# A change to a kernel

A Trainium2 kernel in raw Bass. Each change is traced through the code before it is run; then its result is given, and at the end why.

## The inputs

From the reference program:

~~~python
kernel_name = 'mk_prb_d1_jaxref_r8_7a434a'
_drawn_inputs = setup_inputs
def setup_inputs(seed: int=0):
    np.random.seed(seed)
    _w = jnp.asarray
    def _L0_attn_setup():
        import jax, jax.numpy as jnp
        import numpy as np
        B, N, D = (8, 128, 512)
        H = 8
        HEAD_DIM = D // H
        E = HEAD_DIM // H
        key = jax.random.key(seed)
        ks = jax.random.split(key, 7)
        s = 0.02
        return {'x': jax.random.normal(ks[0], (B, N, D), dtype=jnp.float32), 'Wqk_w': jax.random.normal(ks[1], (2 * HEAD_DIM, D), dtype=jnp.float32) * s, 'Wqk_b': jnp.zeros((2 * HEAD_DIM,), dtype=jnp.float32), 'Wv_w': jax.random.normal(ks[2], (HEAD_DIM, D), dtype=jnp.float32) * s, 'Wv_b': jnp.zeros((HEAD_DIM,), dtype=jnp.float32), 'Wo_w': jax.random.normal(ks[3], (D, HEAD_DIM), dtype=jnp.float32) * s, 'Wo_b': jnp.zeros((D,), dtype=jnp.float32)}
    _L0_attn_in = _L0_attn_setup()
    def _L0_ffn_setup():
        import jax, jax.numpy as jnp
        import numpy as np
        TOP_K = 2
        key = jax.random.key(seed)
        k0, k1, k2 = jax.random.split(key, 3)
        B, S, D, H, E = (4, 256, 512, 512, 8)
        sc = 1.0 / np.sqrt(D).astype(np.float32)
        x = jax.random.normal(k0, (B, S, D), dtype=jnp.float32)
        W_gate = jax.random.normal(k1, (D, E), dtype=jnp.float32) * sc
        b_gate = jnp.zeros((E,), dtype=jnp.float32)
        W_e = jax.random.normal(k2, (E, D, H), dtype=jnp.float32) * sc
        b_e = jnp.zeros((E, H), dtype=jnp.float32)
        return {'x': x, 'W_gate': W_gate, 'b_gate': b_gate, 'W_e': W_e, 'b_e': b_e}
    _L0_ffn_in = _L0_ffn_setup()
    _d = {'L0_attn_x': _L0_attn_in['x'], 'L0_attn_Wqk_w': _L0_attn_in['Wqk_w'], 'L0_attn_Wqk_b': _L0_attn_in['Wqk_b'], 'L0_attn_Wv_w': _L0_attn_in['Wv_w'], 'L0_attn_Wv_b': _L0_attn_in['Wv_b'], 'L0_attn_Wo_w': _L0_attn_in['Wo_w'], 'L0_attn_Wo_b': _L0_attn_in['Wo_b'], 'L0_ffn_W_gate': _L0_ffn_in['W_gate'], 'L0_ffn_b_gate': _L0_ffn_in['b_gate'], 'L0_ffn_W_e': _L0_ffn_in['W_e'], 'L0_ffn_b_e': _L0_ffn_in['b_e']}
    _x0 = _d['L0_attn_x']
    _d['L0_attn_x'] = jax.random.normal(jax.random.fold_in(jax.random.key(seed), 1), (4, 512, 512), dtype=_x0.dtype)
    del _x0
    return _d
def setup_inputs(seed=0):
    import zlib
    import numpy as np
    out = dict(_drawn_inputs(seed))
    spreads = {'L0_attn_Wqk_b': (0.0, 0.8),
     'L0_attn_Wv_b': (0.0, 0.8),
     'L0_attn_Wo_b': (0.0, 0.1),
     'L0_ffn_b_gate': (0.0, 0.1),
     'L0_ffn_b_e': (0.0, 0.1)}
    factors = {'L0_attn_Wqk_w': 8.0, 'L0_attn_Wv_w': 8.0, 'L0_attn_Wo_w': 8.0}
    for name, (base, spread) in spreads.items():
        noise = np.random.default_rng([zlib.crc32(name.encode()), seed]).standard_normal(out[name].shape)
        drawn = base * np.exp(spread * noise) if base else spread * noise
        out[name] = jnp.asarray(drawn.astype(out[name].dtype))
    for name, factor in factors.items():
        out[name] = (out[name] * factor).astype(out[name].dtype)
    return out
~~~

## The kernel

This version passes the check below. Parts that the changes do not touch are left out, as marked.

~~~python
from contextlib import ExitStack
import concourse.bass as bass
from concourse import mybir
F32 = mybir.dt.float32
F32R = mybir.dt.float32r
BF16 = mybir.dt.bfloat16
I32 = mybir.dt.int32
U32 = mybir.dt.uint32
ALU = mybir.AluOpType
ACT = mybir.ActivationFunctionType
AX = mybir.AxisListType
P = 128
B, N, D = 4, 512, 512
T = B * N
NT = T // P
KC = D // P
H, HE = 8, 8
HD = H * HE
G = 2
HG = H // G
NE, F = 8, 512
QT = N // P
NS = (2 * T + NE * (P - 1)) // P
NSE = NS + NS % 2
NC = 2 * NT
EPS = 1e-5
BY_128 = 1.5 * 2.0 ** 30
VC = HE + 1
V0 = 2 * HD
GC = V0 + H * VC
PW = GC + NE
RI = 6
RW = 5
RING = 3
GROUPS = ((0, 2), (2, 4), (4, 6), (6, 8), (8, 12), (12, 16))
# ... lines 36 to 45 left out
K_LAY, Q_LAY = (0, 1, 1, 1), (0, 2, 0, 2)
FREE_0, FREE_1 = NT, 2 * NT
SCORES_AT = 6, 22
assert SCORES_AT[0] + H * QT // 2 <= SCORES_AT[1] and SCORES_AT[1] + H * QT // 2 <= NS
FIRST_HALF, HALVES = 2, 48
UNREAD = 0
def attention_and_experts(nc, x, wqk, bqk, wv, bv, wo, bo, wg, bg, we, be, out):
    x_rows = x.rearrange("b n d -> (b n) d")
    out_rows = out.rearrange("b n d -> (b n) d")
    xn_dram = nc.dram_tensor("xn_rows", (T, D), F32).ap()
    y_dram = nc.dram_tensor("expert_rows", (NS * P, F), F32).ap()
    ctx = ExitStack()
    with ctx:
        def sb(name, shape, dt, where=ctx):
            return where.enter_context(nc.sbuf_tensor(name, shape, dt))
        def sem(name):
            return ctx.enter_context(nc.semaphore(name))
        ident = sb("ident", [P, P], F32)
        before = sb("before", [P, P], BF16)
# ... lines 65 to 69 left out
        bias_o = sb("bias_o", [P, D], F32)
        wo_hi = sb("wo_hi", [P, D], F32R)
        wo_lo = sb("wo_lo", [P, D], F32R)
        proj = sb("proj", [P, NT, PW], F32)
        slots_i = sb("slots_i", [P, 2, NT], I32)
# ... lines 75 to 85 stand in the diff
        rows_era.close()
        rout = ExitStack()
        hot_tile = sb("hot_tile", [P, NC, NSE], F32, rout)
        slot_p = sb("slot_p", [P, 2, NT, NE], F32, rout)
# ... lines 90 to 94 left out
        te_cmp = sb("te_cmp", [P, NS, NE], F32, rout)
        te_f = sb("te_f", [P, NS], F32, rout)
        slot_q = sb("slot_q", [P, 2, NC], F32, rout)
        rout.close()
        sb("row_in_place", [P, RI, D], F32)
        turned_era = ExitStack()
        t_hi = sb("t_hi", [P, 2, D], F32R, turned_era)
        t_lo = sb("t_lo", [P, 2, D], F32R, turned_era)
        turned_era.close()
        hot_row = sb("hot_row", [P, 3, 4, P], F32R)
        hot_val = sb("hot_val", [P, 3, 4, NSE], F32R)
        sb("hot_gap", [P, 4 * D - 12 * P - 12 * NSE], F32)
        sub = ExitStack()
# ... lines 108 to 113 left out
        bias_v = sb("bias_v", [P, HD], F32, sub)
        sub.close()
        lay_0 = sb("lay_0", [P, QT, G * P], F32)
        k_t0 = sb("k_t0", [P, G, N], F32R)
        q_t0 = sb("q_t0", [P, G, N], F32R)
        era = ExitStack()
        bias_e = sb("bias_e", [P, NE, F], F32, era)
# ... lines 121 to 131 stand in the diff
        q_t1 = sb("q_t1", [P, G, N], F32R)
        k_t2 = sb("k_t2", [P, G, N], F32R)
        q_t2 = sb("q_t2", [P, G, N], F32R)
        k_t3 = sb("k_t3", [P, G, N], F32R)
        q_t3 = sb("q_t3", [P, G, N], F32R)
# ... lines 137 to 142 stand in the diff
        ps_l = ctx.enter_context(nc.psum_tensor("ps_l", [P, 4, 512], F32))
        ps_r = ctx.enter_context(nc.psum_tensor("ps_r", [P, RING, 512], F32))
        ps_o = ctx.enter_context(nc.psum_tensor("ps_o", [P, 512], F32))
        ps_y, ps_t = ps_l[:, 0:2, :], ps_l[:, 2:4, :]
# ... lines 147 to 186 left out
        y_made = sem("y_made")
# ... lines 188 to 190 left out
        k_laid = [sem(f"k_laid{b}") for b in range(B)]
        q_laid = [sem(f"q_laid{b}") for b in range(B)]
        misc_filled = sem("misc_filled")
        freed_by_act = sem("freed_by_act")
        freed_by_dve = sem("freed_by_dve")
        scores_ready = sem("scores_ready")
        max_laid = sem("max_laid")
# ... lines 198 to 203 stand in the diff
        ya_in = [sem(f"ya_in{i}") for i in range(NT)]
        yb_in = [sem(f"yb_in{i}") for i in range(NT)]
        y_relu = sem("y_relu")
# ... lines 207 to 218 stand in the diff
                    35: [("q", 2, 0), ("q", 2, 1)]}.get(n, [])
        def batch_scores(b, first, count):
            return [("score", b, HG * (a // (HG * QT)) + a % HG, a // HG % QT) for a in range(first, first + count)]
        def tile_scores(n):
            for b in range(2):
                k = n - SCORES_AT[b]
                if 0 <= k < H * QT // 2 and k % 2 == 0:
                    return batch_scores(b, 2 * k, HG)
            return []
        def tile_maxima(n):
            for b in range(2):
                k = n - SCORES_AT[b]
                if 0 <= k < H * QT // 2:
                    return batch_scores(b, 2 * k, 2)
            return []
        def spread_scores():
            halves = [[] for t in range(2 * 2 * HG * B)]
            left = [("score", b, g * HG + j, i) for b in range(2, B) for g in range(G) for i in range(QT) for j in range(HG)]
            for k in range(HALVES):
                t = FIRST_HALF + k
                for n in range(2 * H * QT * k // HALVES, 2 * H * QT * (k + 1) // HALVES):
                    taken = [item[2] % HG for item in halves[t]] + [2 * (t % 2), 2 * (t % 2) + 1]
                    item = [item for item in left if item[2] % HG not in taken][0]
                    left.remove(item)
                    halves[t].append(item)
            return halves
        half_scores = spread_scores()
        TAIL = ("o", 0), ("o", 1), ("turn", 0), ("out", 0), ("out", 1), ("turn", 1), ("out", 2), ("out", 3)
        ring = [("k", 0, 0), ("k", 0, 1), ("q", 0, 0), ("q", 0, 1)]
        for n in range(NS):
            ring += tile_scores(n) + tile_jobs(n)
        for b in range(B):
# ... lines 251 to 253 left out
        in_tiles = 4 + sum(len(tile_scores(n) + tile_jobs(n)) for n in range(NS))
        in_bank = {item: n % (RING + 1) if n < in_tiles else (n - in_tiles) % RING for n, item in enumerate(ring)}
        user_before = {item: [other for other in ring[:n] if in_bank[other] == in_bank[item]][-1:] for n, item in enumerate(ring)}
        KEPT = ("k", "q", "max", "turn")
# ... lines 258 to 261 left out
        group_scores = {(b, g): [item for item in ring if item[0] == "score" and item[1] == b and item[2] // HG == g] for b in range(B) for g in range(G)}
        def ring_bank(item):
            return ps_r[:, in_bank[item], :] if in_bank[item] < RING else ps_o[:]
        def wait_kept(eng, item):
            if item[0] in KEPT:
                eng.wait_ge(freed_by_act, act_no[item] + 1)
            else:
                eng.wait_ge(freed_by_dve, dve_no[item] + 1)
# ... lines 270 to 272 left out
        def wait_filled(eng, job):
            eng.wait_ge(misc_filled, misc_no[job] + 1)
        def wait_tail(eng, kind, part):
            eng.wait_ge(misc_filled, len(misc_no) + TAIL.index((kind, part)) + 1)
        def logit_pair(half):
            return (ps_t, ps_y)[half]
        def tail_bank(i):
            return (ps_l[:, 2, :], ps_l[:, 3, :], ps_r[:, 2, :], ps_o[:])[i]
# ... lines 281 to 299 left out
        def lay_out(eng, step, steps, b, which):
            s, first, hi_at, lo_at, laid = ((0, 0.0, (2, 10), 18, q_laid[b]) if which == "q" else
                                            (1, 1.0, (2, 18), 10, k_laid[b]))
            exact = proj[:, QT * b:QT * (b + 1), 0:2 * HD].rearrange("p i (h e s) -> p i h e s", e=HE, s=2)[:, :, :, :, s]
            heads = lay[(Q_LAY if which == "q" else K_LAY)[b]][:].rearrange("p i (h c) -> p i h c", c=32)
            for at in hi_at:
                eng.tensor_copy(heads[:, :, :, at:at + HE].bitcast(F32R), exact).then_inc(step, 1)
            eng.memset(heads[:, :, :, 0:2], first).then_inc(step, 1)
            steps[0] += 3
            eng.wait_ge(step, steps[0])
            eng.tensor_tensor(heads[:, :, :, lo_at:lo_at + HE], exact, heads[:, :, :, hi_at[0]:hi_at[0] + HE],
                              ALU.subtract).then_inc(laid, 1)
        block = ctx.enter_context(nc.Block())
        @block.sync
        def _(sp):
# ... lines 315 to 347 left out
            sp.dma_start(bias_e[:], be.rearrange("(a e) h -> a e h", a=1).to_broadcast([P, NE, F])).then_inc(bias_e_in, 16)
# ... lines 349 to 353 left out
            def store(i):
                if i < NT - QT:
                    wait_kept(sp, ("out", i // QT, i % QT))
                else:
                    sp.wait_ge(res_made, i - (NT - QT) + 1)
                sp.dma_start(out_rows[i * P:(i + 1) * P, :], res[:, i % 4, :]).then_inc(res_out[i % 4], 16)
            sp.wait_ge(y_made, NS)
# ... lines 361 to 367 left out
        def _(pool):
            steps = [0]
            def link(ins):
                steps[0] += 1
                ins.then_inc(pool_step, 1)
                pool.wait_ge(pool_step, steps[0])
# ... lines 374 to 387 left out
            def root(g):
                ts = slice(*GROUPS[g])
                pool.wait_ge(var_ready, g + 1)
                link(pool.tensor_scalar(small[:, 0, ts], mv[:, ts, 1], EPS, None, ALU.add))
                pool.tensor_tensor(small[:, 2, ts], small[:, 0, ts], small[:, 4, ts], ALU.pow).then_inc(root_ready, 1)
            def pool_scales(g):
                ts = slice(*GROUPS[g])
                mean, d, r, a, s = mv[:, ts, 0], small[:, 0, ts], small[:, 2, ts], small[:, 1, ts], small[:, 3, ts]
                pool.wait_ge(var_ready, g + 1)
                link(pool.tensor_scalar(d, mv[:, ts, 1], EPS, None, ALU.add))
                link(pool.tensor_tensor(r, d, small[:, 4, ts], ALU.pow))
                link(pool.tensor_tensor(a, r, d, ALU.mult))
                link(pool.tensor_tensor(d, a, r, ALU.mult))
                link(pool.tensor_scalar(a, d, 0.5, -1.5, ALU.mult, ALU.add))
                link(pool.tensor_tensor(s, a, r, ALU.mult))
                pool.tensor_tensor(small[:, 6, ts], mean, s, ALU.mult).then_inc(norm_ready, 1)
                pool.tensor_scalar(small[:, 5, ts], s, -1.0, None, ALU.mult).then_inc(norm_ready, 1)
            def low_half(c):
# ... lines 406 to 408 left out
                cs = slice(2 * half, 2 * half + 2)
                pool.tensor_tensor(w_split[:, e, 1, cs, :], w_split[:, e, 1, cs, :].bitcast(F32), w_split[:, e, 0, cs, :].bitcast(F32),
                                   ALU.subtract).then_inc(w_lo_made, 1)
            for w in (wp_hi, wp_lo):
                pool.memset(v_columns(w[:])[:, :, :, HE].bitcast(F32), 0.0).then_inc(sums_ready, 1)
            pool.memset(bias_p[:, V0:GC].rearrange("p (h e) -> p h e", e=VC)[:, :, HE], float(HD) ** 0.5).then_inc(sums_ready, 1)
            link(pool.memset(small[:, 4, :], -0.5))
# ... lines 416 to 418 left out
            pool.tensor_copy(bias_p[:, V0:GC].rearrange("p (h e) -> p h e", e=VC)[:, :, 0:HE],
                             bias_v[:].rearrange("p (h e) -> p h e", e=HE)).then_inc(sums_ready, 1)
# ... lines 421 to 433 left out
            pool.tensor_scalar(bias_o[:], bias_o[:], 0.5, None, ALU.mult).then_inc(half_bias, 1)
# ... lines 435 to 443 left out
                pool.indirect_dma_start(row_in[:, n % RI, :], None, xn_dram,
                                        bass.IndirectOffsetOnAxis(ap=gather_i[:, n:n + 1], axis=0)).then_inc(rows_in[n % RI], 16)
            for n in range(RI):
                if n == 3:
# ... lines 448 to 454 stand in the diff
                    gather(n + RI)
                if n == FREE_0 - 1:
                    pool.wait_ge(y_made, FREE_0)
                    link(pool.memset(lay_1[:], 0.0))
# ... lines 459 to 467 left out
                    lay_out(pool, pool_step, steps, 2, "q")
                if n == 36:
                    wait_filled(pool, ("k", 2, 1))
# ... lines 471 to 476 stand in the diff
                pool.wait_ge(before_it[i], 16)
                pool.indirect_dma_start(acc[:, i, :], None, y_dram,
# ... lines 479 to 484 stand in the diff
                    add_rows(i - 2, 1, ya_in, yb_in)
        @block.scalar
        def _(act):
            def row(ap):
                return ap.rearrange("(a d) -> a d", a=1).to_broadcast([P, ap.shape[0]])
            act.dma_start(weight_buf(0), wqk).then_inc(weights_in, 16)
            act.dma_start(weight_buf(1)[0:HD], wv).then_inc(weights_in, 16)
            act.dma_start(gate_w[:], wg.rearrange("(c p) e -> p c e", p=P)).then_inc(gate_in, 16)
            act.dma_start(bias_p[:, 0:2 * HD], row(bqk)).then_inc(biases_in, 16)
            act.dma_start(bias_v[:], row(bv)).then_inc(biases_in, 16)
            act.dma_start(bias_p[:, GC:PW], row(bg)).then_inc(biases_in, 16)
            wo_src = wo.rearrange("(c p) k -> p c k", p=P)
            wo_dst = weight_buf(2).rearrange("p (c k) -> p c k", c=KC)
            act.dma_start(wo_dst[:, :, 0:HD], wo_src).then_inc(wo_in, 16)
            act.dma_start(wo_dst[:, :, HD:2 * HD], wo_src).then_inc(wo_in, 16)
            act.dma_start(bias_o[:], row(bo)).then_inc(bias_o_in, 16)
            act.wait_ge(consts_ready, 2)
            act.activation(small[:, 7, 0:1], eps_t[:], ACT.Exp)
            def split_w(c):
# ... lines 504 to 508 left out
                act.activation(w_split[:, e, 0, 2 * half:2 * half + 2, :], w_split[:, e, 1, 2 * half:2 * half + 2, :].bitcast(F32),
                               ACT.Copy).then_inc(w_hi_made, 1)
            def hi(i):
# ... lines 512 to 514 left out
                act.activation(t_hi[:, i % 2, :], ps_t[:, i % 2, :], ACT.Copy).then_inc(hi_made, 1)
            for i in range(NT):
# ... lines 517 to 521 left out
                act.activation(row_mid[:, i % 4, :], x_buf(i), ACT.Identity,
                               bias=small[:, 6, i:i + 1], scale=small[:, 5, i:i + 1]).then_inc(xn_made, 1)
                if i == 0:
                    act.wait_ge(weights_turned, 1)
                    act.activation(wp_hi[:, :, 0:V0], wp_ps[:, :, 0:V0], ACT.Copy).then_inc(weights_split, 1)
                    act.activation(v_columns(wp_hi[:])[:, :, :, 0:HE], wp_ps[:, :, V0:3 * HD].rearrange("p c (h e) -> p c h e", e=HE),
                                   ACT.Copy).then_inc(weights_split, 1)
                    act.wait_ge(gate_in, 16)
                    act.activation(wp_hi[:, :, GC:PW], gate_w[:], ACT.Copy).then_inc(weights_split, 1)
                if i >= 1:
                    hi(i - 1)
                if i == 4:
                    act.wait_ge(weights_turned, 2)
                    act.activation(wo_hi[:], ps_r[:, 2, :], ACT.Copy).then_inc(weights_split, 1)
# ... lines 536 to 540 left out
            act.activation(ramp_ps, ramp[:], ACT.Copy).then_inc(ramp_ready, 1)
            act.activation(lower_ps, lower[:], ACT.Copy).then_inc(ramp_ready, 1)
# ... lines 543 to 545 left out
            tiles = hot_tile[:].rearrange("p (r i) n -> p r i n", r=2)
            for i in range(NT):
# ... lines 548 to 550 left out
                act.activation(hot_val[:, g % 3].rearrange("p (r k) n -> p r k n", r=2)[:, :, k, :], tiles[:, :, i, :],
                               ACT.Copy, scale=token_f[:, i:i + 1]).then_inc(values_hot, 1)
            for c in range(NW + 4, NW + 6):
                split_w(c)
            def rows_high(n):
                act.wait_ge(rows_turned, n + 1)
                if n >= 2:
                    act.wait_ge(y_made, n - 1)
                act.activation(t_hi[:, n % 2, :], ps_t[:, n % 2, :], ACT.Copy).then_inc(rows_hi, 1)
# ... lines 560 to 562 left out
            def keep(kind, b, g):
                job = (kind, b, g)
                wait_filled(act, job)
                if kind == "k":
                    if b == 2:
                        act.wait_ge(y_made, FREE_1)
                    dst = k_t[b][:, g, :]
                elif kind in ("q", "max"):
                    dst = q_t[b][:, g, :]
                else:
                    if b >= 1:
                        wait_filled(act, ("out", b - 1, QT - 1))
                    dst = o_t[:]
                act.activation(dst, ring_bank(job), ACT.Copy).then_inc(freed_by_act, 1)
            for job in ring[0:4]:
                keep(*job)
            for n in range(NS + 1):
                if n < NS:
                    rows_high(n)
                if n == 1:
                    for c in range(NW + 6, 2 * NE):
                        split_w(c)
                if n >= 1:
# ... lines 586 to 596 stand in the diff
                    for half in range(2):
                        act.wait_ge(logits_ready, 2 * n + half + 1)
                        if half == 0 and n >= 2:
                            act.wait_ge(pv_done, n - 1)
                        act.activation(probs[:, n % 2, 2 * half:2 * half + 2, :], logit_pair(half), ACT.Exp).then_inc(exp_done, 1)
                        if half == 0:
                            for job in unit_jobs(b, u):
# ... lines 604 to 617 stand in the diff
                act.activation(o_t[:, halves[part]], ps_y[:, part, halves[part]], ACT.Copy).then_inc(o_kept, 1)
        @block.vector
        def _(dve):
            steps = [0]
            def link(ins):
                steps[0] += 1
                ins.then_inc(dve_step, 1)
                dve.wait_ge(dve_step, steps[0])
            def moments(i):
                x_landed(dve, i)
                link(dve.bn_stats(stats[:, i % 4, :], x_buf(i)))
                dve.bn_aggr(mv[:, i, :], stats[:, i % 4, :]).then_inc(dve_step, 1)
                steps[0] += 1
            def variance(g):
                ts = slice(*GROUPS[g])
                dve.wait_ge(dve_step, steps[0])
                dve.tensor_scalar(ps_o[:, ts], mv[:, ts, 1], EPS, None, ALU.add).then_inc(var_ready, 1)
            ENDS = {end - 1 for first, end in GROUPS[2:]}
            def later_moments(i):
                x_landed(dve, i)
                link(dve.bn_stats(stats[:, i % 4, :], x_buf(i)))
                dve.bn_aggr(mv[:, i, :], stats[:, i % 4, :]).then_inc(var_ready if i in ENDS else dve_step, 1)
                steps[0] += i not in ENDS
            def scales(g):
                ts = slice(*GROUPS[g])
                r, mean = small[:, 2, ts], mv[:, ts, 0]
                d, a, c, s = (ps_o[:, k * NT:(k + 1) * NT][:, ts] for k in range(4))
                dve.wait_ge(var_ready, g + 1)
                dve.wait_ge(root_ready, g + 1)
                link(dve.scalar_tensor_tensor(out=a, in0=r, scalar=-0.5, in1=d, op0=ALU.mult, op1=ALU.mult))
                link(dve.scalar_tensor_tensor(out=c, in0=r, scalar=1.0, in1=a, op0=ALU.mult, op1=ALU.mult))
                link(dve.scalar_tensor_tensor(out=s, in0=c, scalar=1.5, in1=r, op0=ALU.add, op1=ALU.mult))
                dve.scalar_tensor_tensor(out=small[:, 6, ts], in0=mean, scalar=-1.0, in1=s,
                                         op0=ALU.mult, op1=ALU.mult).then_inc(norm_ready, 1)
                dve.tensor_copy(small[:, 5, ts], s).then_inc(norm_ready, 1)
            def low(i):
# ... lines 654 to 656 left out
                dve.tensor_tensor(t_lo[:, i % 2, :], ps_t[:, i % 2, :], t_hi[:, i % 2, :].bitcast(F32),
                                  ALU.subtract).then_inc(lo_made, 1)
            def keep_proj(i):
# ... lines 660 to 663 left out
                dve.tensor_tensor(proj[:, i, :], ps_y[:, i % 2, 0:PW], bias_p[:], ALU.add).then_inc(proj_kept, 1)
            def top(i):
                dve.wait_ge(proj_kept, i + 1)
                logits = proj[:, i, GC:PW]
                link(dve.max(top_v[:, i, :], logits))
                dve.max_index(top_i[:, i, :], top_v[:, i, :], logits).then_inc(dve_step, 1)
# ... lines 670 to 679 left out
            dve.tensor_tensor(wp_lo[:, :, 0:V0], wp_ps[:, :, 0:V0], wp_hi[:, :, 0:V0].bitcast(F32), ALU.subtract).then_inc(weights_split, 1)
            dve.tensor_tensor(v_columns(wp_lo[:])[:, :, :, 0:HE], wp_ps[:, :, V0:3 * HD].rearrange("p c (h e) -> p c h e", e=HE),
                              v_columns(wp_hi[:])[:, :, :, 0:HE].bitcast(F32), ALU.subtract).then_inc(weights_split, 1)
            dve.wait_ge(gate_in, 16)
            dve.wait_ge(weights_split, 5)
            dve.tensor_tensor(wp_lo[:, :, GC:PW], gate_w[:], wp_hi[:, :, GC:PW].bitcast(F32),
                              ALU.subtract).then_inc(weights_split, 1)
# ... lines 687 to 689 left out
            for i in range(NT):
# ... lines 691 to 698 left out
                if i == 4:
                    dve.wait_ge(weights_split, 7)
                    dve.tensor_tensor(wo_lo[:], ps_r[:, 2, :], wo_hi[:].bitcast(F32), ALU.subtract).then_inc(weights_split, 1)
            top_f = ps_o[:, 0:2 * NT].rearrange("p (r i) -> p r i", r=2)
            def choose(first, end, chosen):
                ts = slice(first, end)
# ... lines 705 to 708 left out
                dve.tensor_tensor(chosen, pick[:, 0, ts], pick[:, 1, ts], ALU.add).then_inc(mask_ready, 1)
# ... lines 710 to 727 left out
            dve.tensor_tensor(hot_tile[:], ramp_ps[:, 0:NSE].unsqueeze(1).to_broadcast([P, NC, NSE]),
                              slot_q[:, 1, :].unsqueeze(2).to_broadcast([P, NC, NSE]), ALU.is_equal).then_inc(tiles_hot, 1)
            link(dve.scalar_tensor_tensor(out=slot_q[:, 0, :], in0=slot_q[:, 1, :], scalar=-float(P), in1=slot_f.rearrange("p r i -> p (r i)"),
                                          op0=ALU.mult, op1=ALU.add))
            for g in range(NT // 2):
                if g >= 3:
                    dve.wait_ge(hot_used, g - 2)
                rows = slot_q[:, 0, :].rearrange("p (r i) -> p r i", r=2)[:, :, 2 * g:2 * g + 2]
                dve.tensor_tensor(hot_row[:, g % 3].rearrange("p (r k) c -> p r k c", r=2),
                                  ramp_ps.unsqueeze(1).unsqueeze(1).to_broadcast([P, 2, 2, P]),
                                  rows.unsqueeze(3).to_broadcast([P, 2, 2, P]), ALU.is_equal).then_inc(hot_ready, 1)
            dve.wait_ge(tokens_found, 1)
            dve.tensor_copy(gather_i[:], ps_y[:, 1, 0:NS]).then_inc(gather_ready, 1)
            link(dve.scalar_tensor_tensor(out=ecol[:, 2, :], in0=ecol[:, 1, :], scalar=-BY_128, in1=ecol[:, 0, :], op0=ALU.add, op1=ALU.add))
            link(dve.tensor_scalar(ecol[:, 3, :], ecol[:, 2, :], 1.0 / P, None, ALU.mult))
            dve.tensor_copy(slots_i[:], slot_f).then_inc(dve_step, 1)
            steps[0] += 1
            link(dve.tensor_tensor(te_cmp[:], ecol[:, 3:4, :].to_broadcast([P, NS, NE]),
                                   ramp_ps[:, 0:NS].unsqueeze(2).to_broadcast([P, NS, NE]), ALU.is_le))
            link(dve.tensor_reduce(te_f[:], te_cmp[:], AX.X, ALU.add))
            dve.tensor_scalar(expert_i[:], te_f[:], float(NE - 1), None, ALU.min).then_inc(experts_known, 1)
            def late_low(c):
# ... lines 750 to 752 left out
                cs = slice(2 * half, 2 * half + 2)
                dve.tensor_tensor(w_split[:, e, 1, cs, :], w_split[:, e, 1, cs, :].bitcast(F32), w_split[:, e, 0, cs, :].bitcast(F32),
                                  ALU.subtract).then_inc(w_lo_made, 1)
            dve.wait_ge(w_lo_made, NW)
            late_low(NW)
            def rows_low(n):
                dve.wait_ge(rows_hi, n + 1)
                dve.tensor_tensor(t_lo[:, n % 2, :], ps_t[:, n % 2, :], t_hi[:, n % 2, :].bitcast(F32),
                                  ALU.subtract).then_inc(rows_lo, 1)
            dve.wait_ge(experts_known, 1)
            dve.wait_ge(bias_e_in, 16)
            def maximum(item):
# ... lines 765 to 768 left out
                dve.tensor_reduce(row_max[:, b % 2, h, i:i + 1], ring_bank(item), AX.X, ALU.max).then_inc(freed_by_dve, 1)
            def lay_max(b, g):
# ... lines 771 to 773 left out
                heads = lay[Q_LAY[b]][:].rearrange("p i (h c) -> p i h c", c=32)[:, :, HG * g:HG * (g + 1), :]
                link(dve.tensor_scalar(heads[:, :, :, 0].bitcast(F32R), mx, -1.0, None, ALU.mult))
                dve.scalar_tensor_tensor(out=heads[:, :, :, 1], in0=mx, scalar=-1.0, in1=heads[:, :, :, 0],
                                         op0=ALU.mult, op1=ALU.subtract).then_inc(max_laid, 1)
            for n in range(NS + 1):
                if n < NS:
# ... lines 780 to 782 left out
                if n >= 1:
                    e = dve.value_load(expert_i[0:1, n - 1:n], min_val=0, max_val=NE - 1)
                    dve.wait_ge(y_made, n)
# ... lines 786 to 788 left out
                                      ALU.add).then_inc(y_biased, 1)
                    if NW + 2 + n < 2 * NE:
                        late_low(NW + 2 + n)
                    for item in tile_maxima(n - 1):
# ... lines 793 to 812 stand in the diff
                dve.wait_ge(yb_in[n], 16)
                if n >= 4:
                    dve.wait_ge(res_out[n % 4], 16 * (n // 4))
                wait_filled(dve, job)
                dve.tensor_tensor(res[:, n % 4, :], ring_bank(job), acc[:, n, :], ALU.add).then_inc(freed_by_dve, 1)
# ... lines 818 to 824 stand in the diff
                for u in range(2 * HG):
                    for half in range(2):
                        for item in half_scores[2 * (2 * HG * b + u) + half]:
                            maximum(item)
                            if item == group_scores[item[1], item[2] // HG][-1]:
                                lay_max(item[1], item[2] // HG)
                        if half == 0:
# ... lines 832 to 847 stand in the diff
                n = QT * (B - 1) + i
                dve.wait_ge(yb_in[n], 16)
                dve.wait_ge(res_out[n % 4], 16 * (n // 4))
                wait_tail(dve, "out", i)
                dve.tensor_tensor(res[:, n % 4, :], tail_bank(i), acc[:, n, :], ALU.add).then_inc(res_made, 1)
        @block.tensor
        def _(pe):
            def unread_ones(count):
                for _ in range(count):
                    pe.matmul(ps_r[:, 2, :], ones[:], ones[:].unsqueeze(1).to_broadcast([P, KC, P]), start=True, stop=True)
# ... lines 858 to 860 left out
            for c in range(KC):
                pe.transpose(ps_r[:, c // 2, (c % 2) * 256:(c % 2) * 256 + P], weight_buf(0)[:, c * P:(c + 1) * P], ident[:])
                mm = pe.transpose(ps_r[:, c // 2, (c % 2) * 256 + P:(c % 2) * 256 + P + HD], weight_buf(1)[0:HD, c * P:(c + 1) * P],
                                  ident[0:HD, 0:HD])
            mm.then_inc(weights_turned, 1)
            unread_ones(2)
            def turn(i):
# ... lines 868 to 870 left out
                for c in range(KC):
                    mm = pe.transpose(ps_t[:, i % 2, c * P:(c + 1) * P], row_mid[:, i % 4, c * P:(c + 1) * P], ident[:])
                mm.then_inc(turned, 1)
            def project(i):
# ... lines 875 to 882 left out
                for c in range(KC):
                    ks = slice(c * P, (c + 1) * P)
                    for a, w in ((t_hi, wp_hi), (t_hi, wp_lo), (t_lo, wp_hi)):
                        mm = pe.matmul(ps_y[:, i % 2, 0:PW], a[:, i % 2, ks], w[:, c, :], start=(n == 0), stop=(n == 3 * KC - 1))
                        n += 1
                mm.then_inc(projected, 1)
            for i in range(NT):
                turn(i)
# ... lines 891 to 893 left out
                if i == 3:
                    pe.wait_ge(wo_in, 32)
                    for c in range(KC):
                        mm = pe.transpose(ps_r[:, 2, c * P:(c + 1) * P], weight_buf(2)[:, c * P:(c + 1) * P], ident[:])
                    mm.then_inc(weights_turned, 1)
            project(NT - 1)
            def fill(kind, b, g):
                job = (kind, b, g)
                wait_bank(pe, job)
                bank = ring_bank(job)
                if kind in ("k", "q", "max"):
                    if kind == "k":
                        pe.wait_ge(k_laid[b], 1)
                    elif kind == "q":
                        pe.wait_ge(q_laid[b], 1)
                    else:
                        pe.wait_ge(max_laid, 2 * b + g + 1)
                    src = lay[(K_LAY if kind == "k" else Q_LAY)[b]]
# ... lines 912 to 922 stand in the diff
                    wait_kept(pe, ("turn", b, 0))
                    ts = slice(g * P, (g + 1) * P)
                    pe.matmul(bank, o_t[:, ts], wo_hi[:], start=True, stop=False)
                    mm = pe.matmul(bank, o_t[:, ts], wo_lo[:], start=False, stop=True)
                mm.then_inc(misc_filled, 1)
            def scores(item):
                kind, b, h, i = item
                g, rows = h // HG, slice(32 * (h % HG), 32 * (h % HG) + 32)
# ... lines 931 to 934 left out
                pe.matmul(ring_bank(item), q_t[b][rows, g, i * P:(i + 1) * P], k_t[b][rows, g, :], start=True, stop=True).then_inc(scores_ready, 1)
            def logits(b, u, half):
                g, kt = divmod(u, QT)
# ... lines 938 to 940 left out
                elif half == 1:
                    pe.wait_ge(y_biased, NS)
# ... lines 943 to 945 left out
                if kt == 0 and half == 0:
                    wait_kept(pe, ("max", b, g))
                for k in range(2):
                    j = 2 * half + k
                    rows = slice(32 * j, 32 * j + 32)
                    mm = pe.matmul(logit_pair(half)[:, k, :], k_t[b][rows, g, kt * P:(kt + 1) * P], q_t[b][rows, g, :], start=True, stop=True)
                mm.then_inc(logits_ready, 1)
            def values(b, u):
                g, kt = divmod(u, QT)
                n = 2 * HG * b + u
# ... lines 956 to 966 stand in the diff
                    pe.matmul(ps_t[:, 1, 0:columns], wo_hi[:, 0:P], wo_hi[:, 0:columns], start=True, stop=True)
            unread(2)
            pe.wait_ge(mask_ready, 2)
            counts = ps_y[:, 0, 0:(NT + 1) * NE].rearrange("p (i e) -> p i e", e=NE)
            last = NT - 1
            pe.matmul(counts[:, :, :], before[:], mask[:, :, :], start=True, stop=False)
            for i in range(last):
                behind = NT - i
                pe.matmul(counts[:, i + 1:NT + 1, :], ones[:], mask[:, i:i + 1, :].to_broadcast([P, behind, NE]), start=False, stop=False)
            unread(2)
            pe.wait_ge(mask_ready, 3)
            pe.matmul(counts[:, last, :], before[:], mask_last[:, 0, :], start=False, stop=False)
            mm = pe.matmul(counts[:, NT, :], ones[:], mask_last[:, 0, :], start=False, stop=True)
            mm.then_inc(counted, 1)
            unread(12)
            for job in ring[0:2]:
                fill(*job)
            unread(4)
            for c in range(NC):
# ... lines 986 to 989 left out
                mm = pe.matmul(ps_y[:, 1, 0:NSE], hot_row[:, at[0], at[1], :], hot_val[:, at[0], at[1], :], start=(c == 0), stop=(c == NC - 1))
                if c % 4 == 3 and c < NC - 1:
                    mm.then_inc(hot_used, 1)
                    unread(1 if c // 4 < 4 else 0, D // 2)
            mm.then_inc(tokens_found, 1)
            for job in ring[2:4]:
                fill(*job)
            unread(10)
            def turn_rows(n):
# ... lines 999 to 1001 left out
                for c in range(KC):
                    mm = pe.transpose(ps_t[:, n % 2, c * P:(c + 1) * P], row_in[:, n % RI, c * P:(c + 1) * P], ident[:])
                mm.then_inc(rows_turned, 1)
            pe.wait_ge(experts_known, 1)
            turn_rows(0)
            for n in range(NS):
                last = max(1, min(n, NE - 1))
                e = pe.value_load(expert_i[0:1, n:n + 1], min_val=0, max_val=last)
                if n + 1 < NS:
# ... lines 1011 to 1019 left out
                for c in range(KC):
                    ks = slice(c * P, (c + 1) * P)
                    for a, w in ((t_hi, 0), (t_hi, 1), (t_lo, 0)):
                        rhs = w_split[:, 0:last + 1, w, c, :][:, bass.ds(e, 1), :].rearrange("p a h -> p (a h)")
                        mm = pe.matmul(ps_y[:, n % 2, :], a[:, n % 2, ks], rhs, start=(k == 0), stop=(k == 3 * KC - 1))
                        k += 1
                mm.then_inc(y_made, 1)
                for item in tile_scores(n):
                    scores(item)
                for job in tile_jobs(n):
                    fill(*job)
            pe.wait_ge(rows_lo, NS)
            for b in range(B):
                for u in range(2 * HG):
# ... lines 1034 to 1037 left out
                    for job in unit_jobs(b, u):
                        fill(*job)
                    logits(b, u, 1)
                    for item in half_scores[2 * n + 1]:
                        scores(item)
                    if n >= 1:
                        values(*divmod(n - 1, 2 * HG))
# ... lines 1045 to 1061 stand in the diff
                mm.then_inc(misc_filled, 1)
_INS = ['L0_attn_x', 'L0_attn_Wqk_w', 'L0_attn_Wqk_b', 'L0_attn_Wv_w', 'L0_attn_Wv_b', 'L0_attn_Wo_w', 'L0_attn_Wo_b',
        'L0_ffn_W_gate', 'L0_ffn_b_gate', 'L0_ffn_W_e', 'L0_ffn_b_e']
_OUTS = [((B, N, D), 'float32')]
# ... lines 1066 to 1082 left out
~~~

## The check

Each version is built for the chip and then run in the instruction-level simulator with its race detector on. The run must end, and the outputs must be finite and agree with the reference within bounds. A version can fail by a data race, a semaphore race, a deadlock, NaN or inf, wrong values, a read of memory that it has not written, or a refusal by the build. The simulator fills memory that was never written with NaN and refuses most reads of bytes that still belong to an earlier tile.

## Change 1, to the kernel above

~~~diff
--- before.py
+++ after.py
@@ -75,11 +75,16 @@
         gather_i = sb("gather_i", [P, NS], I32)
         expert_i = sb("expert_i", [P, NS], I32)
         row_mid = sb("row_mid", [P, 4, D], F32)
-        top_v = sb("top_v", [P, NT, 8], F32)
-        top_i = sb("top_i", [P, NT, 8], U32)
-        stats = sb("stats", [P, 4, 6], F32)
-        mv = sb("mv", [P, NT, 2], F32)
-        small = sb("small", [P, 8, NT], F32)
+        chosen_era = ExitStack()
+        top_v = sb("top_v", [P, NT, 8], F32, chosen_era)
+        top_i = sb("top_i", [P, NT, 8], U32, chosen_era)
+        stats = sb("stats", [P, 4, 6], F32, chosen_era)
+        mv = sb("mv", [P, NT, 2], F32, chosen_era)
+        small = sb("small", [P, 8, NT], F32, chosen_era)
+        chosen_era.close()
+        v_first_0 = sb("v_first_0", [P, HG, 2 * VC], F32)
+        v_second_0 = sb("v_second_0", [P, QT, HG, 2 * VC], F32)
+        sb("chosen_gap", [P, 2 * NT * 8 + 4 * 6 + NT * 2 + 8 * NT - (1 + QT) * HG * 2 * VC], F32)
         row_max = sb("row_max", [P, 2, H, QT], F32)
         rows_era = ExitStack()
         row_in = sb("row_in", [P, RI, D], F32, rows_era)
@@ -121,11 +126,11 @@
         w_split = sb("w_split", [P, NE, 2, KC, F], F32R, era)
         era.close()
         res = sb("res", [P, 4, D], F32)
-        o_sum = sb("o_sum", [P, 2, N], F32)
+        o_sum = sb("o_sum", [P, N], F32)
         o_tok = sb("o_tok", [P, QT, P], F32)
         o_exact = sb("o_exact", [P, QT, HD], F32)
-        o_inv = sb("o_inv", [P, QT, HG], F32)
-        sb("bias_gap", [P, NE * F - 4 * D - 2 * N - QT * P - QT * HD - QT * HG], F32)
+        o_inv = sb("o_inv", [P, QT, HG, G], F32)
+        sb("bias_gap", [P, NE * F - 4 * D - N - QT * P - QT * HD - QT * H], F32)
         lay_1 = sb("lay_1", [P, QT, G * P], F32)
         lay_2 = sb("lay_2", [P, QT, G * P], F32)
         k_t1 = sb("k_t1", [P, G, N], F32R)
@@ -137,6 +142,8 @@
         probs = sb("probs", [P, 2, HG, N], F32)
         o_t = sb("o_t", [P, N], F32R)
         acc = sb("acc", [P, NT, D], F32)
+        v_first = sb("v_first", [P, B - 1, HG, 2 * VC], F32)
+        v_second = sb("v_second", [P, NT - QT, HG, 2 * VC], F32)
         lay = [lay_0, lay_1, lay_2]
         k_t = [k_t0, k_t1, k_t2, k_t3]
         q_t = [q_t0, q_t1, q_t2, q_t3]
@@ -198,6 +205,7 @@
         logits_ready = sem("logits_ready")
         exp_done = sem("exp_done")
         pv_done = sem("pv_done")
+        values_wide = sem("values_wide")
         o_kept = sem("o_kept")
         o_laid = sem("o_laid")
         acc_in = [sem(f"acc_in{i}") for i in range(NT)]
@@ -207,12 +215,16 @@
         half_bias = sem("half_bias")
         res_made = sem("res_made")
         res_out = [sem(f"res_out{s}") for s in range(4)]
+        def first_values(b):
+            return v_first[:, b - 1] if b else v_first_0[:]
+        def second_values(b):
+            return v_second[:, QT * (b - 1):QT * b] if b else v_second_0[:]
         def unit_jobs(b, u):
             plan = {(0, 0): [("max", 1, 1)], (0, 1): [("k", 3, 0)], (0, 2): [("k", 3, 1)], (0, 3): [("q", 3, 0)], (0, 4): [("q", 3, 1)],
                     (1, 0): [("max", 2, 0)], (2, 0): [("max", 2, 1)], (2, 5): [("max", 3, 0)], (3, 2): [("max", 3, 1)]}.get((b, u), [])
-            last = {2: [("o", b - 1, 1)], 3: [("turn", b - 1, 0)], 4: [("out", b - 1, 0)], 5: [("out", b - 1, 1)],
+            last = {2: [("o", b - 1, 0)], 3: [("turn", b - 1, 0)], 4: [("out", b - 1, 0)], 5: [("out", b - 1, 1)],
                     6: [("out", b - 1, 2)], 7: [("out", b - 1, 3)]}.get(u, [])
-            return plan + (last if b >= 1 else []) + ([("o", b, 0)] if u == 6 else [])
+            return plan + (last if b >= 1 else [])
         def tile_jobs(n):
             return {15: [("max", 0, 0)], 19: [("k", 1, 0), ("k", 1, 1)],
                     21: [("q", 1, 0), ("q", 1, 1)], 23: [("max", 0, 1)], 31: [("max", 1, 0)], 33: [("k", 2, 0), ("k", 2, 1)],
@@ -448,7 +460,16 @@
                     pool.wait_ge(experts_known, 1)
                 gather(n)
             pool.wait_ge(half_bias, 1)
+            def widen(b):
+                tiles = slice(QT * b, QT * (b + 1))
+                heads = proj[:, tiles, V0:GC].rearrange("p i (g j e) -> p i g j e", g=G, e=VC)
+                pool.tensor_copy(first_values(b)[:, :, 0:VC], heads[:, 0, 0]).then_inc(values_wide, 1)
+                pool.tensor_copy(second_values(b)[:, :, :, VC:2 * VC], heads[:, :, 1]).then_inc(values_wide, 1)
             for n in range(NS):
+                if n == 10:
+                    pool.memset(v_first_0[:, :, VC:2 * VC], 0.0).then_inc(values_wide, 1)
+                    pool.memset(v_second_0[:, :, :, 0:VC], 0.0).then_inc(values_wide, 1)
+                    widen(0)
                 pool.wait_ge(y_relu, n + 1)
                 pool.tensor_tensor(row_mid[:, n % 4, :], row_mid[:, n % 4, :], bias_o[:], ALU.add).then_inc(y_done, 1)
                 if n + RI < NS:
@@ -471,6 +492,10 @@
                     lay_out(pool, pool_step, steps, 3, "k")
             wait_filled(pool, ("max", 1, 1))
             lay_out(pool, pool_step, steps, 3, "q")
+            pool.wait_ge(y_made, NS)
+            pool.memset(v_first[:, :, :, VC:2 * VC], 0.0).then_inc(values_wide, 1)
+            pool.memset(v_second[:, :, :, 0:VC], 0.0).then_inc(values_wide, 1)
+            widen(1)
             for s in range(4):
                 pool.wait_ge(y_out[s], 16 * ((NS - s + 3) // 4))
             def add_rows(i, r, before_it, landed):
@@ -479,6 +504,8 @@
                                         bass.IndirectOffsetOnAxis(ap=slots_i[:, r, i:i + 1], axis=0),
                                         compute_op=ALU.add).then_inc(landed[i], 16)
             for i in range(NT + 2):
+                if i in (6, 12):
+                    widen(i // 6 + 1)
                 if i < NT:
                     add_rows(i, 0, acc_in, ya_in)
                 if i >= 2:
@@ -586,11 +613,11 @@
                     relu(n - 1)
                     for job in tile_jobs(n - 1):
                         keep(*job)
-            def keep_o(b, g):
-                act.wait_ge(pv_done, 2 * HG * b + HG * (g + 1))
-                if 2 * b + g >= 2:
-                    wait_filled(act, ("o", b - 1, g))
-                act.activation(o_sum[:, g, :], ps_o[:], ACT.Copy).then_inc(o_kept, 1)
+            def keep_o(b):
+                act.wait_ge(pv_done, 2 * HG * (b + 1))
+                if b >= 1:
+                    wait_filled(act, ("o", b - 1, 0))
+                act.activation(o_sum[:], ps_o[:], ACT.Copy).then_inc(o_kept, 1)
             for b in range(B):
                 for u in range(2 * HG):
                     n = 2 * HG * b + u
@@ -604,14 +631,12 @@
                                 if job[0] in KEPT:
                                     keep(*job)
                     if u == 0 and b >= 1:
-                        keep_o(b - 1, 1)
-                    if u == HG:
-                        keep_o(b, 0)
+                        keep_o(b - 1)
             halves = [slice(N // 2 * part, N // 2 * (part + 1)) for part in range(2)]
             act.wait_ge(pv_done, 2 * HG * B)
-            wait_filled(act, ("o", B - 2, 1))
+            wait_filled(act, ("o", B - 2, 0))
             for part in range(2):
-                act.activation(o_sum[:, 1, halves[part]], ps_o[:, halves[part]], ACT.Copy).then_inc(o_kept, 1)
+                act.activation(o_sum[:, halves[part]], ps_o[:, halves[part]], ACT.Copy).then_inc(o_kept, 1)
             wait_filled(act, ("out", B - 2, QT - 1))
             for part in range(2):
                 wait_tail(act, "turn", part)
@@ -793,20 +818,24 @@
                         maximum(item)
                         if item == group_scores[item[1], item[2] // HG][-1]:
                             lay_max(item[1], item[2] // HG)
-            def lay_o(b, g):
-                job = ("o", b, g)
+            def lay_sums(bank, ts):
+                count = ts.stop - ts.start
+                sums = bank.rearrange("p (i j c) -> p i j c", j=HG, c=32)[:, ts, :, 0:G * VC].rearrange("p i j (g e) -> p i j g e", g=G)
+                exact = o_exact[:, ts].rearrange("p i (g j e) -> p i g j e", g=G, e=HE)
+                link(dve.reciprocal(o_inv[:, ts], sums[:, :, :, :, HE]))
+                link(dve.tensor_tensor(exact[:, :, 0], sums[:, :, :, 0, 0:HE],
+                                       o_inv[:, ts, :, 0].unsqueeze(3).to_broadcast([P, count, HG, HE]), ALU.mult))
+                return dve.tensor_tensor(exact[:, :, 1], sums[:, :, :, 1, 0:HE],
+                                         o_inv[:, ts, :, 1].unsqueeze(3).to_broadcast([P, count, HG, HE]), ALU.mult)
+            def lay_o(b):
+                job = ("o", b, 0)
                 wait_filled(dve, job)
-                sums = ring_bank(job).rearrange("p (i j c) -> p i j c", j=HG, c=32)
-                if b >= 1 and g == 0:
+                if b >= 1:
                     wait_filled(dve, ("turn", b - 1, 0))
-                link(dve.reciprocal(o_inv[:], sums[:, :, :, HE]))
-                cs = slice(g * HG * HE, (g + 1) * HG * HE)
-                exact = o_exact[:, :, cs].rearrange("p i (j e) -> p i j e", e=HE)
-                dve.tensor_tensor(exact, sums[:, :, :, 0:HE], o_inv[:].unsqueeze(3).to_broadcast([P, QT, HG, HE]), ALU.mult).then_inc(freed_by_dve, 1)
+                lay_sums(ring_bank(job), slice(0, QT)).then_inc(freed_by_dve, 1)
                 wait_kept(dve, job)
-                link(dve.tensor_copy(o_tok[:, :, cs].bitcast(F32R), o_exact[:, :, cs]))
-                dve.tensor_tensor(o_tok[:, :, HD + g * HG * HE:HD + (g + 1) * HG * HE], o_exact[:, :, cs],
-                                  o_tok[:, :, cs], ALU.subtract).then_inc(o_laid, 1)
+                link(dve.tensor_copy(o_tok[:, :, 0:HD].bitcast(F32R), o_exact[:]))
+                dve.tensor_tensor(o_tok[:, :, HD:2 * HD], o_exact[:], o_tok[:, :, 0:HD], ALU.subtract).then_inc(o_laid, 1)
             def result(b, i):
                 n = QT * b + i
                 job = ("out", b, i)
@@ -818,7 +847,7 @@
             def serve(jobs):
                 for kind, b, g in jobs:
                     if kind == "o":
-                        lay_o(b, g)
+                        lay_o(b)
                     elif kind == "out":
                         result(b, g)
             for b in range(B):
@@ -832,16 +861,10 @@
                             serve(unit_jobs(b, u))
             def lay_half(piece):
                 wait_tail(dve, "o", piece)
-                tiles = range(QT // 2 * piece, QT // 2 * (piece + 1))
-                ts = slice(tiles[0], tiles[-1] + 1)
-                cs = slice(HG * HE, 2 * HG * HE)
-                sums = ps_r[:, piece, :].rearrange("p (i j c) -> p i j c", j=HG, c=32)
-                exact = o_exact[:, :, cs].rearrange("p i (j e) -> p i j e", e=HE)
-                link(dve.reciprocal(o_inv[:, ts], sums[:, ts, :, HE]))
-                link(dve.tensor_tensor(exact[:, ts], sums[:, ts, :, 0:HE], o_inv[:, ts].unsqueeze(3).to_broadcast([P, QT // 2, HG, HE]), ALU.mult))
-                link(dve.tensor_copy(o_tok[:, ts, cs].bitcast(F32R), o_exact[:, ts, cs]))
-                dve.tensor_tensor(o_tok[:, ts, HD + HG * HE:HD + 2 * HG * HE], o_exact[:, ts, cs], o_tok[:, ts, cs],
-                                  ALU.subtract).then_inc(o_laid, 1)
+                ts = slice(QT // 2 * piece, QT // 2 * (piece + 1))
+                link(lay_sums(ps_r[:, piece, :], ts))
+                link(dve.tensor_copy(o_tok[:, ts, 0:HD].bitcast(F32R), o_exact[:, ts]))
+                dve.tensor_tensor(o_tok[:, ts, HD:2 * HD], o_exact[:, ts], o_tok[:, ts, 0:HD], ALU.subtract).then_inc(o_laid, 1)
             for piece in range(2):
                 lay_half(piece)
             for i in range(QT):
@@ -912,11 +935,11 @@
                     for i in range(QT):
                         mm = pe.transpose(bank[:, i * P:(i + 1) * P], src[:, i, g * P:(g + 1) * P], ident[:])
                 elif kind == "o":
-                    pe.wait_ge(o_kept, 2 * b + g + 1)
+                    pe.wait_ge(o_kept, b + 1)
                     for i in range(QT):
-                        mm = pe.transpose(bank[:, i * P:(i + 1) * P], o_sum[:, g, i * P:(i + 1) * P], ident[:])
+                        mm = pe.transpose(bank[:, i * P:(i + 1) * P], o_sum[:, i * P:(i + 1) * P], ident[:])
                 elif kind == "turn":
-                    pe.wait_ge(o_laid, 2 * b + 2)
+                    pe.wait_ge(o_laid, b + 1)
                     for i in range(QT):
                         mm = pe.transpose(bank[:, i * P:(i + 1) * P], o_tok[:, i, :], ident[:])
                 else:
@@ -956,11 +979,19 @@
                 pe.wait_ge(exp_done, 2 * (n + 1))
                 if n == 0:
                     wait_kept(pe, [item for item in ring if in_bank[item] == RING][-1])
-                elif kt == 0:
-                    pe.wait_ge(o_kept, 2 * b + g)
+                elif u == 0:
+                    pe.wait_ge(o_kept, b)
+                if u == 0:
+                    pe.wait_ge(values_wide, 2 * (b + 3 if b else 2))
                 for j in range(HG):
-                    mm = pe.matmul(ps_o[32 * j:32 * j + VC, :], proj[:, QT * b + kt, V0 + (g * HG + j) * VC:V0 + (g * HG + j + 1) * VC], probs[:, n % 2, j, :],
-                                   start=(kt == 0), stop=(kt == QT - 1))
+                    if g == 1:
+                        values_of = second_values(b)[:, kt, j, :]
+                    elif kt == 0:
+                        values_of = first_values(b)[:, j, :]
+                    else:
+                        values_of = proj[:, QT * b + kt, V0 + j * VC:V0 + (j + 1) * VC]
+                    rows = slice(32 * j, 32 * j + (VC if g == 0 and kt > 0 else 2 * VC))
+                    mm = pe.matmul(ps_o[rows, :], values_of, probs[:, n % 2, j, :], start=(u == 0), stop=(u == 2 * HG - 1))
                 mm.then_inc(pv_done, 1)
             def unread(count, columns=D):
                 for _ in range(count):
@@ -1045,17 +1076,17 @@
             values(B - 1, 2 * HG - 1)
             for kind, part in TAIL:
                 if kind == "o":
-                    pe.wait_ge(o_kept, 2 * B + part)
+                    pe.wait_ge(o_kept, B + part)
                     pe.wait_ge(freed_by_act, len(act_no))
                     pe.wait_ge(freed_by_dve, len(dve_no))
                     for i in range(QT // 2 * part, QT // 2 * (part + 1)):
-                        mm = pe.transpose(ps_r[:, part, i * P:(i + 1) * P], o_sum[:, 1, i * P:(i + 1) * P], ident[:])
+                        mm = pe.transpose(ps_r[:, part, i * P:(i + 1) * P], o_sum[:, i * P:(i + 1) * P], ident[:])
                 elif kind == "turn":
-                    pe.wait_ge(o_laid, 2 * B + part)
+                    pe.wait_ge(o_laid, B + part)
                     for i in range(QT // 2 * part, QT // 2 * (part + 1)):
                         mm = pe.transpose(ps_y[:, part, i * P:(i + 1) * P], o_tok[:, i, :], ident[:])
                 else:
-                    pe.wait_ge(o_kept, 2 * B + 2 + part // 2)
+                    pe.wait_ge(o_kept, B + 2 + part // 2)
                     ts = slice(part * P, (part + 1) * P)
                     pe.matmul(tail_bank(part), o_t[:, ts], wo_hi[:], start=True, stop=False)
                     mm = pe.matmul(tail_bank(part), o_t[:, ts], wo_lo[:], start=False, stop=True)
~~~

### Trace

1. Hunks in order.
   - `chosen_era` closes over `top_v`, `top_i`, `stats`, `mv` and `small`. `v_first_0`, `v_second_0` and a gap take their bytes.
   - `o_sum` loses its group dimension, `o_inv` gains one, and `bias_gap` is recomputed.
   - `v_first` and `v_second` follow `acc`. Semaphore `values_wide` is new.
   - `unit_jobs` keeps one ("o", b-1, 0) at u=2 and drops the one at u=6.
   - Pool gains `widen` and memsets at n=10, after `y_made` NS, and at i=6 and 12.
   - Act: `keep_o(b)` runs once per batch; the tail copies change.
   - Vector: `lay_sums`, `lay_o` and `lay_half` cover both groups.
   - Tensor: new `o_kept` and `o_laid` thresholds, and `values` accumulates over all 8 units into 18 rows per head slot.

2. Space of the first overlay, in floats. The old tensors take 128+128+24+32+128 = 440. The new ones take 72+288 = 360, and the gap is 440-5*72 = 80. `row_max` therefore stays in place.

3. Space of the second. The bias area holds 2048+512+512+256+32 plus the gap, 4096 in all, and QT*H = 32 matches `o_inv`. Behind it come lay_1 and lay_2 (2048), six k/q tensors (6144), probs 4096, o_t 512 and acc 8192, which reach 20992. `v_first` 216 and `v_second` 864 end at 22072. `w_split` spans 8*2*4*512 = 32768 in the same place, so the peak does not grow and the new tensors lie in expert 5's weights.

4. Can the pool memsets at n=10 hit live statistics? The 360 floats cover top_v, top_i, stats, mv (280..312) and small rows 0 to 2 (312..360). Act reads `small[:, 6]` and `small[:, 5]` (from 392 up), and its early Exp writes row 7; all lie in the gap. Before n=10 the pool passed `pool.wait_ge(y_relu, n + 1)` with n=9. That relu follows `y_made`, whose matmuls need `experts_known` and `rows_lo`. Vector issues both after the printed routing work and after `scales`. The statistics readers are ordered. The body of `choose` is partly left out, but it sits before that point.

5. Does the pool read `proj` once written? `widen(0)` at n=10 is behind the same chain, since Vector's `keep_proj` precedes routing. The later calls also follow it, and nothing printed overwrites `proj`.

6. `v_first` and `v_second` over `w_split`: the pool has `pool.wait_ge(y_made, NS)` before those memsets. Matmul completion is in program order, so every expert read is finished. The weight splits were inputs to those matmuls. This overlay closes there.

7. Are all 18 columns initialised? For the first tile, the memset covers VC:2*VC and the copy 0:VC. For the second group, the memset covers 0:VC and the copy VC:2*VC. The parts are disjoint, so memset and copy need no order between them. `heads[:, 0, 0]` is tile 0, group 0, shape [P,4,9]. `heads[:, :, 1]` is [P,4,4,9], equal to its destination. Everything is SBUF fp32, which the pool may access.

8. `values_wide` counts: two memsets and two copies give 4, and b=0 waits 2*2 = 4. Two more memsets and `widen(1)` give 8, and b=1 waits 2*4 = 8. `widen(2)` gives 10 against 10, `widen(3)` 12 against 12. Each threshold equals the total issued so far by a single engine, so all those increments are required and no later one can stand in before its wait is safe: b=0 could pass early only if a later memset finished before an earlier copy. The Trainium skill's GPSIMD page says the cores are not barriered between instructions, but an instruction completes only when all eight have signalled, and each core takes instructions in order. Completion is therefore in order.

9. Accumulation by hand, j=1, rows 32..49.
   - u=0: `first_values`, 18 rows, start=True. Bits clear for that bank and quadrant; rows 32..40 get group 0 and rows 41..49 get zeros.
   - u=1..3: proj columns, 9 rows, adding to 32..40.
   - u=4..7: `second_values`, 18 rows, adding 0 to the first nine and group 1 to the last nine; stop at u=7.
   Could the second half overwrite rather than add? The start matmul set bits on all those rows and columns, and other j use other quadrants, so it adds. The PSUM page's per-quadrant bits agree. The zero columns multiply finite exponentials.

10. Does anything read or restart `ps_o` in mid-batch? The removed g=1 start goes with the removed u=4 `keep_o`. `keep_o(b)` waits pv_done 8(b+1), and values(b,0) waits `o_kept` ≥ b. Ring items past `in_tiles` use only banks 0..2. No overlap on the bank follows. Rows 18..31 of each quadrant are copied too; ring jobs such as k transposes filled that bank whole earlier, and the first value unit waits for its last ring user.

11. `o_kept` sequence: 1, 2, 3 from b=0..2, then tail halves 4, 5, then o_t halves 6, 7. `fill("o", b)` waits b+1. Tail "o" waits 4, 5 and "out" waits B+2+part//2, that is 6, 6, 7, 7. Each matches the data it needs. `o_laid` is 1, 2, 3, then 4, 5; turn waits b+1 and the tail 4, 5.

12. Overwrites of `o_sum`: `keep_o(b)` waits for ("o", b-1, 0), filled in unit (b,2), before unit (b+1,0). The tail copy waits for ("o", 2, 0), filled in unit (3,2). Both jobs exist in the new plan.

13. Is `o_tok` protected in the tail, now that no `lay_o(3)` waits for turn 2? `lay_half` begins with `wait_tail(dve, "o", piece)`, a count of `misc_filled` past every ordinary job, including turn 2. Piece 1 writes tiles 2..3 while the tail turn 0 reads 0..1. That suspicion fails.

14. `lay_sums` shapes: the bank view has columns 32j+9g+e. The reciprocal is [P,count,4,2] on both sides. Products are [P,count,4,8], with one PSUM input and `o_inv` in SBUF. Head order in `o_exact` is (g j e), the order the Wo rows had. Reciprocal and first product are linked; before `o_tok` is formed, `wait_kept` or `link` covers the second product.

15. Deadlock around unit (b,0): PE issues both logits, then values(b-1,7), giving pv_done 8b. Act does its two exps, then `keep_o(b-1)`. PE needs it only in unit (b,1) and for "o" in (b,2). Vector lays it in unit 2 and PE turns it in unit 3. Removing the u=6 job shifts the banks, but `user_before` is derived from the ring, and every wait names an earlier item. `widen` has no waits, so PE's wait for widen(2) needs the pool's `y_out` waits and add_rows through i=5; the acc loads that feed them are in lines left out.

16. Weighing: storage, counts, accumulation bits and tail ordering all close. The riskiest access is the memset of `v_second_0` over the routing statistics, closed by `pool.wait_ge(y_relu, n + 1)` of trip 9. What remains is hidden code: the readers in `choose` and the acc loads. The forecast is that the version will pass.

Verdict before the run: it passes the check (chance of passing: 88 in 100).

### Result

The version passed the check. It also gave the right result on a Trainium2 chip.

## Why change 1 passed

A near version failed with a data race:

~~~text
RaceCondition: Single-core race (core 0)
READ(v_first) without proper synchronization with prior op WRITE(v_first) which is Pool instruction #186, but this READ is only synchronized with Pool instructions through #185.
Prior Instruction I-678 :  PL TensorCopy out=[dt.float32@v_first_set:[[216, 128], [18, 4], [1, 9]]] in=[dt.float32@proj_set+960:[[3328, 128], [1, 36]]]  update:S[values_wide]++1
Current Instruction I-6906 :  PE Matmult wait:S[values_wide]>=6 out=[dt.float32@ps_o_set:[[512, 18], [1, 512]]] in=[dt.float32@probs_set:[[4096, 128], [1, 512]], dt.float32@v_first_set:[[216, 128], [1, 18]]] start_tensor_calc=True stop_tensor_calc=False tile_size=(128, 32) tile_position=(0, 0) 
~~~

From that version to this one:

~~~diff
--- before.py
+++ after.py
@@ -983,5 +983,5 @@
                     pe.wait_ge(o_kept, b)
                 if u == 0:
-                    pe.wait_ge(values_wide, 2 * (b + 2 if b else 2))
+                    pe.wait_ge(values_wide, 2 * (b + 3 if b else 2))
                 for j in range(HG):
                     if g == 1:
~~~

Batches 1 to 3 share one counter for the widened values, so the place most easily broken is the threshold at which the tensor queue starts a batch. The pool raises `values_wide` by 4 for batch 0, two memsets and two copies. It adds 2 for the memsets of `v_first` and `v_second`, then 2 for each of `widen(1)`, `widen(2)` and `widen(3)`. The totals are 4, 8, 10 and 12. `pe.wait_ge(values_wide, 2 * (b + 3 if b else 2))` asks for exactly those.

The near version had `b + 2`, so batch 1 asked for 6. That count is reached by batch 0's four and the later two memsets, before either copy of `widen(1)`. The message shows this: the Matmult has `wait:S[values_wide]>=6`, and is synchronized with Pool only through #185. The copy into `v_first`, #186, comes next. The same slip gives batches 2 and 3 thresholds of 8 and 10, each one `widen` short (not run).

The deciding rule comes from the code's counting and the message: the wait must ask for at least the increments issued through the last write that is read. The zero halves are safe too, because the memsets precede the copies on the pool queue and are in the count.

The trace in hindsight. Step 8 decided it: totals of 4, 8, 10 and 12 against waits of the same values, the very count the near version missed by 2. Step 4 rested on the left-out body of `choose`, and step 15 on the left-out acc loads. The pass in the simulator settles the overlay over the statistics and the absence of a deadlock there, and the right result on the chip agrees.

To carry over. When several batches share one semaphore and one-time memsets also increment it, add up the increments through the last write each batch reads, and compare that total with the threshold for every batch, the first one after the memsets above all.
